# A change to a kernel

A Trainium2 kernel in raw Bass. Each change is traced through the code before it is run; then its result is given, and at the end why.

## The inputs

The reference program's inputs, by name, type and shape:

~~~text
x: float32 [16, 224, 512]
ctx_1024: float32 [16, 750, 512]
ctxb_2048x32: float32 [16, 750, 32]
g_xattn: float32 [1]
g_ffn: float32 [1]
L0_xattn_Wq: float32 [512, 512]
L0_xattn_bq: float32 [512]
L0_xattn_Wk: float32 [512, 512]
L0_xattn_bk: float32 [512]
L0_xattn_Wv: float32 [512, 512]
L0_xattn_bv: float32 [512]
L0_xattn_Wo: float32 [512, 512]
L0_xattn_bo: float32 [512]
L0_ffn_router_w: float32 [512, 16]
L0_ffn_wg_r: float32 [16, 512, 128]
L0_ffn_wu_r: float32 [16, 512, 128]
L0_ffn_wd_r: float32 [16, 128, 512]
L0_ffn_wg_s: float32 [2, 512, 256]
L0_ffn_wu_s: float32 [2, 512, 256]
L0_ffn_wd_s: float32 [2, 256, 512]
~~~

## The kernel

This version passes the check below. Parts that the changes do not touch are left out, as marked.

~~~python
from contextlib import ExitStack
import concourse.bass as bass
from concourse import mybir
F32 = mybir.dt.float32
F32R = mybir.dt.float32r
BF16 = mybir.dt.bfloat16
I32 = mybir.dt.int32
U32 = mybir.dt.uint32
ACT = mybir.ActivationFunctionType
ALU = mybir.AluOpType
AX = mybir.AxisListType
P = 128
B, L, D = 16, 224, 512
S, NF = 750, 32
H, DH = 16, 32
DC = D // P
HC = H // DC
QT, QW = 2, L // 2
KT, KW = 6, S // 6
# ... lines 20 to 24 left out
HALF_N = (512, S - 512)
HALF_K = (376, S - 376)
E_R = 16
TICKS = KT // 2 * HC
PHASES = KT // 2
PIECES = QT * H
ROWS = 3 * DH
SHIFTED = ROWS + 2
LOWEST = -3.4028234e38
# ... lines 34 to 40 stand in the diff
BANKS = 3
ITEMS = len(BODY)
BEFORE = len(SETUP) + len(FIRST) - ITEMS
def place(b, name):
    if not isinstance(b, int):
        return BEFORE + BODY.index(name)
    if b < 0:
        return SETUP.index(name)
    if b == 0:
        return len(SETUP) + FIRST.index(name)
# ... lines 51 to 63 left out
def attention_phase(nc, x, ctx_t, ctxb, g_xattn, wq, bq, wk, bk, wv, bv, wo, bo, router_w,
# ... lines 65 to 67 left out
    energy_dram = nc.dram_tensor("energy", (B, S), F32, kind="Internal").ap()
    gate_dram = nc.dram_tensor("gate", (B, S), F32, kind="Internal").ap()
    es = ExitStack()
    with es:
        def sb(name, shape, dt=F32):
            return es.enter_context(nc.sbuf_tensor(name, shape, dt))
        def ps(name, shape):
            return es.enter_context(nc.psum_tensor(name, shape, F32))
        def sem(name):
            return es.enter_context(nc.semaphore(name))
        wk_hi, wk_lo, wv_hi, wv_lo = (weights[:, i, :].rearrange("p (c n) -> p c n", c=DC) for i in range(4))
        wq_sb = sb("wq_sb", [P, DC, D])
        wo_sb = sb("wo_sb", [P, DC, D])
        with ExitStack() as last_use:
            raw = last_use.enter_context(nc.sbuf_tensor("shared_raw", [P, DC * (2 * MID_S + D)], F32))
        gu_raw = raw[:, 0:DC * 2 * MID_S].rearrange("p (c n) -> p c n", c=DC)
        d_raw = raw[:, DC * 2 * MID_S:].rearrange("p (c n) -> p c n", c=DC)
        ctx_raw = sb("ctx_raw", [P, DC, S])
        ctx_hi = sb("ctx_hi", [P, DC, S], F32R)
        sb("raw_end", [P, DC * (2 * MID_S + D - 2 * S)])
        ctx_lo = parts[:, 0:DC * S].rearrange("p (c s) -> p c s", c=DC)
# ... lines 89 to 94 stand in the diff
        q_stack = sb("q_stack", [P, H, L], F32R)
        v_sb = sb("v_sb", [P, KT, D])
        probs_t = sb("probs_t", [P, 2, HC, 2 * L])
        acc = sb("acc", [P, HC, L])
        x_in = sb("x_in", [QW, QT, D])
        x_res = sb("x_res", [QW, QT, D])
        xn_t = sb("xn_t", [P, DC, L])
        out_t = sb("out_t", [P, DC, L])
        rw_sb = sb("rw_sb", [P, DC, E_R])
        logit_sb = sb("logit_sb", [QW, QT, E_R])
        gate_b = sb("gate_b", [P, S])
        bo_t = sb("bo_t", [P, D])
# ... lines 107 to 110 left out
        bq_col = sb("bq_col", [P, DC])
        bk_col = sb("bk_col", [P, DC])
# ... lines 113 to 128 left out
        proj = [ps(f"proj{i}", [P, 512]) for i in range(BANKS)]
        pv = ps("pv", [P, 512])
        wk_in = sem("wk_in")
        wv_in = sem("wv_in")
        wq_in = sem("wq_in")
# ... lines 134 to 143 stand in the diff
        gate_ready = sem("gate_ready")
        tanh_ready = sem("tanh_ready")
        bvwo_done = sem("bvwo_done")
        bo_ready = sem("bo_ready")
# ... lines 148 to 150 left out
        gate_loaded = sem("gate_loaded")
# ... lines 152 to 158 left out
        q_stored = sem("q_stored")
# ... lines 160 to 165 left out
        ctx_lo_done = [sem(f"ctx_lo_done{r}") for r in range(2)]
# ... lines 167 to 192 left out
        Q_SET = 16 * 2 * 2
        TABS = 16 * 5
        KEY_N = len(KEYS)
        NORM_STEPS = 7
        PAIRS = HC // 2
        def stored_before(n, c):
            return n * (DC // 2) + c // 2
        def ticks(b, c, u):
            return b * DC * TICKS + c * TICKS + u
        def phases(b, c, p):
# ... lines 203 to 215 stand in the diff
            def in_register(value):
                return value if isinstance(value, int) else sp.snap(sp.to_reg(value))
            def wait_both(first, first_count, second, second_count):
                first_count, second_count = in_register(first_count), in_register(second_count)
# ... lines 220 to 227 left out
            def reload_raw(n, d):
                sp.wait_ge(ctx_lo_done[d % 2], (n - 1) * 2 + d // 2 + 1)
                load_raw(n, d)
            def load_gate(n):
                sp.dma_start(gate_b[:, :], gate_dram[bass.ds(n, 1), :].broadcast_to([P, S])).then_inc(gate_loaded, 16)
# ... lines 233 to 239 stand in the diff
                sp.wait_ge(lo_done, n * KEY_N + KEYS.index(f"K{c}b") + 1)
                for part, k_sb in enumerate((k_hi, k_lo)):
                    sp.dma_start(k_dram[bass.ds(n, 1), c, part, :, :, :].rearrange("a j p s -> (a j p) s"),
                                 k_sb[:, c % 2, :].bitcast(F32)).then_inc(k_stored[c % 2], 16)
            def load_stack(n, c, tiles_done=None):
                tiles_done = None if tiles_done is None else in_register(tiles_done)
                q_landed = in_register(Q_SET * (n * 2 + c // 2 + 1))
                k_landed = in_register(K_SET * (stored_before(n, c) + 1))
                if tiles_done is not None:
                    sp.wait_ge(st_done, tiles_done)
                sp.wait_ge(q_stored, q_landed)
                for rows, w in (((0, 2 * DH), (0, 2)), ((2 * DH, ROWS), (0, 1))):
                    sp.dma_start(q_stack[rows[0]:rows[1], c * HC:(c + 1) * HC, :].bitcast(F32),
                                 q_dram[bass.ds(n, 1), c, :, w[0]:w[1], :, :].rearrange("a j w p q -> (a w p) j q"))\
                        .then_inc(stacked[c], 16)
                sp.wait_ge(k_stored[c % 2], k_landed)
                for row, part in enumerate((0, 0, 1)):
                    sp.dma_start(k_stack[row * DH:(row + 1) * DH, c * HC:(c + 1) * HC, :].bitcast(F32),
                                 k_dram[bass.ds(n, 1), c, part, :, :, :].rearrange("a j p s -> (a p) j s"))\
                        .then_inc(stacked[c], 16)
            def store_x1(m, b):
                wait_both(proj_read[bank_of(b, "O0")], turn_of(b, "O0") + 1,
                          proj_read[bank_of(b, "O1")], turn_of(b, "O1") + 1)
                sp.dma_start(x1[bass.ds(m * L, L), :].rearrange("(t p) d -> p t d", p=QW), x_res[:, :, :])\
                    .then_inc(x1_stored, 16)
            def store_rows(m):
                sp.wait_ge(xn2_ready, m * QT + QT)
                sp.dma_start(xn_rows[bass.ds(m * L, L), :].rearrange("(t p) d -> p t d", p=QW), x_res[:, :, :])\
# ... lines 268 to 270 left out
                          proj_read[bank_of(b, "YT1")], turn_of(b, "YT1") + 1)
                sp.dma_start(xn_cols[bass.ds(m, 1), :, :, :].rearrange("a p c q -> p (a c) q"), xn_t[:, :, :])\
                    .then_inc(cols_stored, 16)
            def store_logits(m, b):
# ... lines 275 to 302 stand in the diff
            def batch(b, first, last):
                n = b + 1
                if not last:
                    if first:
                        sp.wait_ge(proj_done[bank_of(-1, "XT1")], turn_of(-1, "XT1") + 1)
# ... lines 308 to 313 left out
                load_stack(b, 3, None if first else ticks(b, 0, 0))
# ... lines 315 to 354 left out
        def _(pool):
            pool.memset(ident[:, :], 0.0).then_inc(consts, 1)
            pool.memset(minus_half[:, :], -0.5).then_inc(consts, 1)
            pool.memset(three_halves[:, :], 1.5).then_inc(consts, 1)
            pool.memset(zeros[:, :], 0.0).then_inc(consts, 1)
            pool.memset(ones_col[:, :], 1.0).then_inc(consts, 1)
            pool.wait_ge(consts, 5)
# ... lines 362 to 368 stand in the diff
            def norm_factor(p, normalized=None):
                def link(ins, n):
                    ins.then_inc(pool_chain, 1)
                    pool.wait_ge(pool_chain, p * NORM_STEPS + n)
# ... lines 373 to 377 left out
                link(nc.gpsimd.tensor_tensor(newton[:, :], newton[:, :], three_halves[0:QW, :], ALU.add), 5)
# ... lines 379 to 384 left out
            def ctx_remainder(n, d):
                pool.wait_ge(ctx_hi_done, n * DC + d + 1)
                remainder(ctx_lo[:, d, :], ctx_raw[:, d, :], ctx_hi[:, d, :]).then_inc(ctx_lo_done[d % 2], 1)
            def key_low(n, name):
                s, c, at, w = key_half(name)
                pool.wait_ge(hi_done, n * KEY_N + s + 1)
                remainder(k_lo[:, c % 2, at:at + w], fresh[:, s % 2, 0:w], k_hi[:, c % 2, at:at + w]).then_inc(lo_done, 1)
            def tiles(c, p, pair, k):
                return probs_t[0:KW, (c * PHASES + p) % 2, 2 * pair:2 * pair + 2, k * L:(k + 1) * L]
            def add_first(b, c, pair):
                if pair == 0 and not (isinstance(b, int) and b == 0 and c == 0):
                    pool.wait_ge(summed, b * DC + c)
                pool.wait_ge(exped, ticks(b, c, 2 * pair + 2))
                nc.gpsimd.tensor_tensor(acc[0:KW, 2 * pair:2 * pair + 2, :], tiles(c, 0, pair, 0), tiles(c, 0, pair, 1),
                                        ALU.add).then_inc(added, 1)
            def add_pair(b, c, p, pair):
                both = acc[0:KW, 2 * pair:2 * pair + 2, :]
                pool.wait_ge(exped, ticks(b, c, p * HC + 2 * pair + 2))
                pool.wait_ge(added, phases(b, c, p - 1) * PAIRS + pair + 1)
                nc.gpsimd.tensor_tensor(both, both, tiles(c, p, pair, 0), ALU.add).then_inc(half_added, 1)
# ... lines 405 to 423 stand in the diff
                    add_pair(b - 1, 3, 2, 1)
                add_first(b, 0, 0)
                if not last:
                    norm_factor(1 if first else 2 * b, None if first else (xn2_ready, (b - 1) * QT))
                add_first(b, 0, 1)
                if not last:
                    ctx_remainder(n, 0)
                add_pair(b, 0, 1, 0)
                if not last:
                    ctx_remainder(n, 2)
# ... lines 434 to 471 left out
                nc.gpsimd.tensor_tensor(x_res[:, :, :], x_res[:, :, :],
                                        bo_t[0:QW, :].unsqueeze(1).broadcast_to([QW, QT, D]), ALU.add).then_inc(res_ready, 1)
# ... lines 474 to 477 left out
                batch(b, False, False)
            batch(B - 1, False, True)
            add_pair(B - 1, 3, 2, 1)
# ... lines 481 to 488 stand in the diff
                    act.wait_ge(ctx_used, b * (DC - 1) + d + 1)
                elif b is not None:
                    act.wait_ge(proj_done[bank_of(b, "V5")], turn_of(b, "V5") + 1)
                act.activation(ctx_hi[:, d, :], ctx_raw[:, d, :], ACT.Copy).then_inc(ctx_hi_done, 1)
# ... lines 493 to 509 stand in the diff
                act.wait_ge(proj_done[bank], turn_of(b, f"V{kt}") + 1)
                if not (isinstance(n, int) and n == 0):
                    act.wait_ge(pv_done, phases(n - 1, DC - 1, kt // 2) + 1)
                act.activation(v_sb[0:KW, kt, :], proj[bank][0:KW, :], ACT.Copy).then_inc(proj_read[bank], 1)
            def copy_turned(b, name, t):
                bank = bank_of(b, name)
                act.wait_ge(proj_done[bank], turn_of(b, name) + 1)
                act.activation(xn_t[:, :, t * QW:(t + 1) * QW],
                               proj[bank][:, 0:DC * QW].rearrange("p (c q) -> p c q", c=DC), ACT.Copy)\
                    .then_inc(proj_read[bank], 1)
# ... lines 520 to 524 left out
            def exponential(b, c, u):
                act.wait_ge(st_done, ticks(b, c, u) + 1)
                p = u // HC
                if not (isinstance(b, int) and ticks(b, c, u) < 2 * HC):
                    if u % HC == 0:
                        act.wait_ge(pv_done, phases(b, c, p) - 1)
                    if u % 2 == 0:
                        act.wait_ge(added, (phases(b, c, p) - 2) * PAIRS + u % HC // 2 + 1)
                act.activation(probs_t[0:KW, (c * PHASES + p) % 2, u % HC, :], st[u % 2][0:KW, 0:2 * L], ACT.Exp)\
                    .then_inc(exped, 1)
            def shift_high(b, c, body):
# ... lines 536 to 539 left out
                act.activation(shift_rows[:, 0, :], proj[bank][0:HC * QT, 0:QW], ACT.Copy).then_inc(shift_hi_done, 1)
            def shared_high(i):
                c = i % DC
                if i < DC:
                    act.wait_ge(gu_in, 16)
                    act.activation(shared["gu_hi"][:, c, :], gu_raw[:, c, :], ACT.Copy).then_inc(shared_hi, 1)
                else:
                    act.wait_ge(d_in, 16)
                    act.activation(shared["d_hi"][:, c, :], d_raw[:, c, :], ACT.Copy).then_inc(shared_hi, 1)
            def place_shift(b, c, body):
                act.wait_ge(proj_read[bank_of(body, f"SH{c}")], turn_of(body, f"SH{c}") + 1)
                if not (isinstance(b, int) and b == 0):
                    act.wait_ge(st_done, ticks(b - 1, c, TICKS))
                for part in range(2):
                    act.dma_start(q_stack[ROWS + part:ROWS + part + 1, c * HC:(c + 1) * HC, :].bitcast(F32)
# ... lines 555 to 584 stand in the diff
                    exponential(b, 0, u)
                    if u == 3:
                        copy_values(b, 4, b)
                    if u == 5:
                        copy_values(b, 5, b)
                    if u == 8:
                        place_shift(b, 1, b)
                    if not last and u in (4, 6, 7, 8):
                        ctx_high(n, (4, 6, 7, 8).index(u), b)
# ... lines 594 to 667 left out
        def _(dve):
# ... lines 669 to 675 left out
            def norm_statistics(rows, p, base):
# ... lines 677 to 683 left out
                nc.vector.tensor_scalar(var_eps[:, :], moments[:, :, 1], EPS, None, ALU.add).then_inc(var_ready, 1)
# ... lines 685 to 697 left out
            def add_result(b, t, m):
# ... lines 699 to 702 left out
                nc.vector.scalar_tensor_tensor(x_res[:, t, :], proj[bank][0:QW, :], tanh_g[0:QW, :], x_res[:, t, :],
                                               ALU.mult, ALU.add).then_inc(proj_read[bank], 1)
            def ctx_remainder(n, d):
                dve.wait_ge(ctx_hi_done, n * DC + d + 1)
                nc.vector.tensor_tensor(ctx_lo[:, d, :], ctx_raw[:, d, :], ctx_hi[:, d, :].bitcast(F32), ALU.subtract)\
                    .then_inc(ctx_lo_done[d % 2], 1)
            def shared_low(i):
# ... lines 710 to 712 left out
                nc.vector.tensor_tensor(lo[:, c, :], raw[:, c, :], hi[:, c, :].bitcast(F32), ALU.subtract)\
                    .then_inc(shared_lo, 1)
            def query_low(n, i, b):
                bank = bank_of(b, f"Q{i}")
# ... lines 717 to 724 stand in the diff
                bank = bank_of(b, name)
                dve.wait_ge(proj_done[bank], turn_of(b, name) + 1)
                if not (isinstance(n, int) and n == 0 and s < 2):
                    dve.wait_ge(lo_done, n * KEY_N + s - 1)
                if s == 0:
                    dve.wait_ge(gate_loaded, n * 16 + 16)
                nc.vector.scalar_tensor_tensor(fresh[:, s % 2, 0:w], proj[bank][:, 0:w], bk_col[:, c:c + 1],
                                               gate_b[:, at:at + w], ALU.add, ALU.mult).then_inc(proj_read[bank], 1)
            def maximum(b, h, t):
                dve.wait_ge(scored, pieces(b, h, t) + 1)
                nc.vector.tensor_reduce(neg_max[:, h // HC % 2, h % HC, t:t + 1], score[0:QW, 0:S], axis=AX.X, op=ALU.max,
                                        negate=True).then_inc(maxed, 1)
# ... lines 737 to 741 left out
            def shift_low(b, c, body):
                bank = bank_of(body, f"SH{c}")
                dve.wait_ge(shift_hi_done, b * DC + c + 1)
                nc.vector.tensor_tensor(shift_rows[:, 1, :], proj[bank][0:HC * QT, 0:QW], shift_rows[:, 0, :].bitcast(F32),
                                        ALU.subtract).then_inc(proj_read[bank], 1)
            def normalize_output(b, c, base, body=None):
                dve.wait_ge(summed, b * DC + c + 1)
                if body is not None:
                    dve.wait_ge(proj_done[bank_of(body, "O1")], turn_of(body, "O1") + 1)
                links[0] += 1
                nc.vector.tensor_scalar(pv[:, 0:L], pv[:, 0:L], LOWEST, None, ALU.max).then_inc(dve_chain, 1)
                link(nc.vector.reciprocal(out_t[:, c, :], pv[:, L:2 * L]), base)
# ... lines 754 to 765 stand in the diff
            link(nc.vector.reciprocal(e_rec[0:B, :], e_max[0:B, :]))
            link(nc.vector.tensor_scalar(gate_b[0:B, :], gate_b[0:B, :], 1.0 / NF, e_rec[0:B, :], ALU.mult, ALU.mult))
# ... lines 768 to 791 stand in the diff
            for h in (HC, HC + 1):
                for t in range(QT):
                    maximum(0, h, t)
# ... lines 795 to 900 left out
        def _(pe):
            pe.wait_ge(consts, 6)
# ... lines 903 to 906 left out
            def turn_x(n, t, b):
# ... lines 908 to 912 left out
                ins.then_inc(proj_done[bank_of(b, f"XT{t}")], 1)
# ... lines 914 to 928 left out
            def project_q(i, b, steps):
                name = f"Q{i}"
                bank = take_proj(b, name) if steps[0] == 0 else proj[bank_of(b, name)]
                if steps[0] == 0 and i == 0:
                    for t in range(QT):
                        pe.wait_ge(proj_read[bank_of(b, f"XT{t}")], turn_of(b, f"XT{t}") + 1)
                for step in range(*steps):
                    k, d = divmod(step, DC)
                    c = 2 * i + k
                    ins = nc.tensor.matmul(bank[:, k * L:(k + 1) * L], wq_sb[:, d, c * P:(c + 1) * P], xn_t[:, d, :],
                                           start=(d == 0), stop=(d == DC - 1))
                if steps[1] == 2 * DC:
                    ins.then_inc(proj_done[bank_of(b, name)], 1)
            def project_k(n, name, b, chunks):
                _, c, at, w = key_half(name)
                bank = take_proj(b, name) if chunks[0] == 0 else proj[bank_of(b, name)]
                for d in range(*chunks):
                    if name == "K0a":
                        pe.wait_ge(ctx_lo_done[d % 2], n * 2 + d // 2 + 1)
                    for k, (wp, xp) in enumerate(((wk_hi, ctx_hi), (wk_hi, ctx_lo), (wk_lo, ctx_hi))):
                        ins = nc.tensor.matmul(bank[:, 0:w], wp[:, d, c * P:(c + 1) * P], xp[:, d, at:at + w],
                                               start=(d == 0 and k == 0), stop=(d == DC - 1 and k == 2))
                if chunks[1] == DC:
                    ins.then_inc(proj_done[bank_of(b, name)], 1)
            def project_v(kt, b, chunks):
                name = f"V{kt}"
                bank = take_proj(b, name) if chunks[0] == 0 else proj[bank_of(b, name)]
                for d in range(*chunks):
                    for k, (xp, wp) in enumerate(((ctx_hi, wv_hi), (ctx_hi, wv_lo), (ctx_lo, wv_hi))):
                        ins = nc.tensor.matmul(bank[0:KW, :], xp[:, d, kt * KW:(kt + 1) * KW], wp[:, d, :],
                                               start=(d == 0 and k == 0), stop=(d == DC - 1 and k == 2))
                    if kt == KT - 1 and d < DC - 1:
                        ins.then_inc(ctx_used, 1)
                if chunks[1] == DC:
                    ins.then_inc(proj_done[bank_of(b, name)], 1)
# ... lines 964 to 973 left out
            def score_rows(b, h, t):
                if h % HC == 0 and t == 0:
                    pe.wait_ge(stacked[h // HC], STACK_SET * (b + 1))
                if not (isinstance(b, int) and pieces(b, h, t) == 0):
                    pe.wait_ge(maxed, pieces(b, h, t))
                at = 0
                for w in HALF_N:
                    ins = nc.tensor.matmul(score[0:QW, at:at + w], q_stack[0:ROWS, h, t * QW:(t + 1) * QW],
                                           k_stack[0:ROWS, h, at:at + w], start=True, stop=True)
                    at += w
                ins.then_inc(scored, 1)
# ... lines 985 to 989 left out
            def turn_shift(b, c, body):
                bank = take_proj(body, f"SH{c}")
                pe.wait_ge(maxed, pieces(b, c * HC + HC, 0))
                nc.tensor.transpose(bank[0:HC * QT, 0:QW], neg_max[:, c % 2, :, :].rearrange("q j t -> q (j t)"),
                                    ident[0:QW, 0:QW]).then_inc(proj_done[bank_of(body, f"SH{c}")], 1)
            def score_columns(b, c, u):
# ... lines 996 to 1000 left out
                for k in range(2):
                    kt = u // HC * 2 + k
# ... lines 1003 to 1005 left out
            def attend(b, c, p):
# ... lines 1007 to 1009 left out
                if c == 0:
                    body = b if p == 2 else -1 if fixed and b == 0 else b - 1
                    for kt in (2 * p, 2 * p + 1):
                        pe.wait_ge(proj_read[bank_of(body, f"V{kt}")], turn_of(body, f"V{kt}") + 1)
                pe.wait_ge(exped, ticks(b, c, p * HC + HC))
                for k in range(2):
                    kt = 2 * p + k
                    for j in range(HC):
                        at = (c * HC + j) * DH
                        ins = nc.tensor.matmul(pv[j * DH:(j + 1) * DH, 0:L], v_sb[0:KW, kt, at:at + DH],
                                               probs_t[0:KW, (c * PHASES + p) % 2, j, k * L:(k + 1) * L],
                                               start=(kt == 0), stop=(kt == KT - 1))
                ins.then_inc(pv_done, 1)
            def sum_up(b, c):
                pe.wait_ge(added, phases(b, c, PHASES) * PAIRS)
                for j in range(HC):
                    ins = nc.tensor.matmul(pv[j * DH:(j + 1) * DH, L:2 * L], ones_col[0:KW, :], acc[0:KW, j, :],
                                           start=True, stop=True)
# ... lines 1028 to 1068 stand in the diff
                score_columns(b, 0, 0)
                next_scores(b, 6, 0)
                project_v(4, b, (0, 2))
                score_columns(b, 0, 1)
                project_v(4, b, (2, 3))
                next_scores(b, 6, 1)
                score_columns(b, 0, 2)
                project_v(4, b, (3, 4))
                project_v(5, b, (0, 1))
# ... lines 1078 to 1309 left out
def experts_phase(nc, x1, xn_rows, xn_cols, logits, g_ffn, w_gu, w_d, shared, out):
    y_slots = nc.dram_tensor("y_slots", (SLOT_TILES * P, D), F32, kind="Internal").ap()
    outer = ExitStack()
    with outer:
        def sb(name, shape, dt=F32):
            return outer.enter_context(nc.sbuf_tensor(name, shape, dt))
# ... lines 1316 to 1318 left out
        xc_in = outer.enter_context(nc.semaphore("xc_in"))
        xc_ready = outer.enter_context(nc.semaphore("xc_ready"))
# ... lines 1321 to 1324 left out
        total_stored = outer.enter_context(nc.semaphore("total_stored_h"))
        y_stored = [outer.enter_context(nc.semaphore(f"y_stored{k}")) for k in range(ASTEP)]
        inner = ExitStack()
        with inner:
            def sbi(name, shape, dt=F32):
                return inner.enter_context(nc.sbuf_tensor(name, shape, dt))
# ... lines 1331 to 1337 left out
            routed_in = inner.enter_context(nc.semaphore("routed_in"))
            down_in = inner.enter_context(nc.semaphore("down_in"))
            index_ready = inner.enter_context(nc.semaphore("index_ready"))
            gathered = [inner.enter_context(nc.semaphore(f"gathered{k}")) for k in range(ASTEP)]
# ... lines 1342 to 1354 left out
def slot_work(nc):
    with ExitStack() as es:
        def sb(name, shape, dt=F32):
            return es.enter_context(nc.sbuf_tensor(name, shape, dt))
        return {
            "logit": sb("logit", [QW, NTK, E_R]),
            "before": sb("before", [QW, P]),
# ... lines 1362 to 1375 left out
def head_and_slots(nc, x1, xn_rows, xn_cols, logits, g_ffn, w_gu, w_d, shared, gu_sb, d_sb, ident2, routed_in, down_in,
# ... lines 1377 to 1379 left out
    with es:
        def sb(name, shape, dt=F32):
            return es.enter_context(nc.sbuf_tensor(name, shape, dt))
        def ps(name):
            return es.enter_context(nc.psum_tensor(name, [P, 512], F32))
        def sem(name):
            return es.enter_context(nc.semaphore(name))
        SC = MID_S // P
        LOADS = 4
        logit, before, ones, slot_iota, slot_iota_h, probs2, picked, any_pick, slot_e, key, run_t, row_hot, in_tile, full, passed = (
            work[name] for name in ("logit", "before", "ones", "slot_iota", "slot_iota_h", "probs2", "picked", "any_pick",
                                    "slot_e", "key", "run_t", "row_hot", "in_tile", "full", "passed"))
# ... lines 1392 to 1531 left out
        def _(act):
            def columns_high(g, d):
# ... lines 1534 to 1536 left out
                act.activation(xc_hi[:, d, :], xc[:, d, :], ACT.Copy).then_inc(columns_hi, 1)
# ... lines 1538 to 1542 left out
            def hidden_high(g, j):
# ... lines 1544 to 1546 left out
                act.activation(hid_hi[:, j, :], hid_s[:, j % 2, :], ACT.Copy).then_inc(hid_hi_done, 1)
# ... lines 1548 to 1589 left out
        def _(dve):
# ... lines 1591 to 1608 left out
            def finish(g):
                dve.wait_ge(total_in, 16 * (g + 1))
                for t in range(GT):
                    dve.wait_ge(down_done, GT * g + t + 1)
                    nc.vector.scalar_tensor_tensor(total[:, t, :], down_bank[t][0:QW, :], tanh_g2[0:QW, :], total[:, t, :],
                                                   ALU.mult, ALU.add).then_inc(total_ready, 1)
# ... lines 1615 to 1636 left out
            nc.vector.tensor_tensor(probs2[:, :, :], logit[:, :, :], by_expert(top[:, :]), ALU.subtract).then_inc(shifted, 1)
# ... lines 1638 to 1734 left out
            nc.vector.scalar_tensor_tensor(slot_token[:, :], table[:, 0:SLOT_TILES], float(QW), table_low[:, :],
                                           ALU.mult, ALU.add).then_inc(slots_done, 1)
# ... lines 1737 to 1805 left out
def split_columns(nc, dve, xc, xc_parts, chain, at, xc_ready, chunks=range(DC)):
    high, low = xc_parts[:, 0, :, :], xc_parts[:, 1, :, :]
    ahead = 0
    for n, d in enumerate(chunks):
        while ahead < min(n + 2, len(chunks)):
            nc.vector.tensor_copy(high[:, chunks[ahead], :], xc[:, chunks[ahead], :]).then_inc(chain, 1)
            ahead += 1
        dve.wait_ge(chain, at + n + 1)
        nc.vector.tensor_tensor(low[:, d, :], xc[:, d, :], high[:, d, :].bitcast(F32), ALU.subtract).then_inc(xc_ready, 1)
def routed_experts(nc, xn_rows, xn_cols, y_slots, gu_sb, d_sb, ident2, slot_token, tile_expert, prev_expert,
# ... lines 1816 to 1818 left out
    with es:
        def sb(name, shape, dt=F32):
            return es.enter_context(nc.sbuf_tensor(name, shape, dt))
        def ps(name):
            return es.enter_context(nc.psum_tensor(name, [P, 512], F32))
        def sem(name):
            return es.enter_context(nc.semaphore(name))
# ... lines 1826 to 1853 left out
        def _(pool):
            pool.memset(spare[:, :], 0.0).then_inc(spare_set, 1)
            pool.wait_ge(spare_set, 1)
            def take_waits(n):
                nc.gpsimd.tensor_tensor(spare[:, n:n + 1], spare[:, 7:8], spare[:, 7:8], ALU.add).then_inc(spare_set, 1)
# ... lines 1859 to 1885 left out
        def _(act):
            def copy_y(q, k, i, first):
# ... lines 1888 to 1892 left out
                act.activation(y_sb[:, k, :], y_bank[k % 2][:, :], ACT.Copy).then_inc(y_copied, 1)
# ... lines 1894 to 2002 left out
def shared_and_combine(nc, x1, xn_cols, y_slots, shared, tanh_g2, weight, slot_i, xc, xc_parts, xc_in, xc_ready,
                       total_stored, y_stored, out):
    es = ExitStack()
    with es:
        def sb(name, shape, dt=F32):
            return es.enter_context(nc.sbuf_tensor(name, shape, dt))
        def ps(name):
            return es.enter_context(nc.psum_tensor(name, [P, 512], F32))
        def sem(name):
            return es.enter_context(nc.semaphore(name))
# ... lines 2013 to 2080 left out
        def _(pool):
            pool.memset(spare2[:, :], 0.0).then_inc(spare_set2, 1)
            pool.wait_ge(spare_set2, 1)
            def take_waits(n):
                nc.gpsimd.tensor_tensor(spare2[:, n:n + 1], spare2[:, 7:8], spare2[:, 7:8], ALU.add).then_inc(spare_set2, 1)
# ... lines 2086 to 2114 left out
        def _(dve):
# ... lines 2116 to 2122 left out
            def light(l, t):
# ... lines 2124 to 2127 left out
                nc.vector.scalar_tensor_tensor(total_l[:, l, t, :], routed_l[:, l, t, 0, :], weight[:, 0, at:at + 1],
                                               total_l[:, l, t, :], ALU.mult, ALU.add).then_inc(light_chain, 1)
# ... lines 2130 to 2134 left out
            for g in range(HEAVY):
# ... lines 2136 to 2164 left out
                for t in range(GT):
                    dve.wait_ge(routed_used, GT * g + t + 1)
                    dve.wait_ge(down_done, PRE4["down_done"] + GT * g + t + 1)
                    nc.vector.scalar_tensor_tensor(total[:, t, :], down_bank[t][0:QW, :], tanh_g2[0:QW, :], total[:, t, :],
                                                   ALU.mult, ALU.add).then_inc(bank_read, 1)
# ... lines 2170 to 2226 left out
def program(nc, x, ctx_t, ctxb, g_xattn, wq, bq, wk, bk, wv, bv, wo, bo,
# ... lines 2228 to 2233 left out
    with memory:
        weights = memory.enter_context(nc.sbuf_tensor("weights", [P, 4, DC * D], F32R))
# ... lines 2236 to 2246 left out
~~~

## The check

Each version is built for the chip and then run in the instruction-level simulator with its race detector on. The run must end, and the outputs must be finite and agree with the reference within bounds. A version can fail by a data race, a semaphore race, a deadlock, NaN or inf, wrong values, a read of memory that it has not written, or a refusal by the build. The simulator fills memory that was never written with NaN and refuses most reads of bytes that still belong to an earlier tile.

## Change 1, to the kernel above

~~~diff
--- before.py
+++ after.py
@@ -34,7 +34,7 @@
 BODY = ("V4", "V5", "O0", "SH1", "O1", "XT0", "XT1", "K0a", "Q0", "K0b", "SH2", "Q1", "K1a",
         "K1b", "K2a", "K2b", "K3a", "SH3", "K3b", "YT0", "YT1", "LG", "V0", "V1", "SH0", "V2", "V3")
 OF_LAST = ("O0", "O1", "YT0", "YT1", "LG")
-SETUP = ("XT0", "XT1", "K0a", "Q0", "K0b", "Q1", "K1a", "K1b", "K2a", "K2b", "K3a", "K3b", "V0", "V1", "V2", "V3", "SH0")
+SETUP = ("XT0", "XT1", "Q0", "Q1", "V0", "V1", "K0a", "K0b", "K1a", "K1b", "K2a", "K2b", "K3a", "K3b", "V2", "SH0", "V3")
 FIRST = tuple(i for i in BODY if i not in OF_LAST)
 LAST = ("V4", "V5", "O0", "SH1", "O1", "SH2", "SH3", "YT0", "YT1", "LG")
 KEYS = ("K0a", "K0b", "K1a", "K1b", "K2a", "K2b", "K3a", "K3b")
@@ -89,6 +89,8 @@
         fresh = sb("fresh", [P, 2, HALF_K[0]])
         k_hi = sb("k_hi", [P, 2, S], F32R)
         k_lo = sb("k_lo", [P, 2, S], F32R)
+        with ExitStack() as first_use:
+            ctxb_sb = first_use.enter_context(nc.sbuf_tensor("ctxb_sb", [ROWS, B * S * NF // ROWS], F32))
         k_stack = sb("k_stack", [P, H, S], F32R)
         q_hi = sb("q_hi", [P, 2, L], F32R)
         q_lo = sb("q_lo", [P, 2, L], F32R)
@@ -134,10 +136,13 @@
         bias_in = sem("bias_in")
         tabs_in = sem("tabs_in")
         energy_summed = sem("energy_summed")
-        ctxb_in = sem("ctxb_in")
+        ctxb_in = [sem(f"ctxb_in{i}") for i in range(2)]
+        ones_in = sem("ones_in")
         consts = sem("consts")
-        w_hi = sem("w_hi")
-        w_lo = sem("w_lo")
+        wk_lo_done = sem("wk_lo_done")
+        wk_hi_done = sem("wk_hi_done")
+        wv_hi_done = sem("wv_hi_done")
+        wv_lo_done = sem("wv_lo_done")
         energy_out = sem("energy_out")
         energy_in = sem("energy_in")
         gate_out = sem("gate_out")
@@ -203,13 +208,19 @@
             return b * DC * PHASES + c * PHASES + p
         def pieces(b, h, t):
             return b * PIECES + h * QT + t
-        flat_v = v_sb[:, :, :].rearrange("p k n -> p (k n)")
+        def query_parts(n, i):
+            if isinstance(n, int) and n == 0 and i == 1:
+                return k_hi[:, 1, 0:2 * L].rearrange("p (k q) -> p k q", k=2), k_lo[:, 1, 0:2 * L].rearrange("p (k q) -> p k q", k=2)
+            return q_hi, q_lo
         flat_p = probs_t[:, :, :, :].rearrange("p r j q -> p (r j q)")
-        ENERGY_ROWS = B * S * NF // (KT * D)
-        ENERGY_EACH = KT * D // NF
+        ENERGY_ROWS = ROWS
+        ENERGY_EACH = B * S // ENERGY_ROWS
+        ENERGY_HALVES = ((0, ENERGY_EACH // 2), (ENERGY_EACH // 2, ENERGY_EACH))
+        ONES_H = H // 4
         wk_tmp = flat_p[:, 0:DC * D].rearrange("p (c n) -> p c n", c=DC)
         wv_tmp = v_sb[:, 0:DC, :]
         energy_sb = out_t[0:ENERGY_ROWS, 0, 0:ENERGY_EACH]
+        ones_rows = k_stack[ROWS:SHIFTED, :, :].bitcast(F32)
         block = es.enter_context(nc.Block())
         @block.sync
         def _(sp):
@@ -233,7 +244,7 @@
             def store_q(n, i, b):
                 sp.wait_ge(proj_read[bank_of(b, f"Q{i}")], turn_of(b, f"Q{i}") + 1)
                 for k in range(2):
-                    for part, q_sb in enumerate((q_hi, q_lo)):
+                    for part, q_sb in enumerate(query_parts(n, i)):
                         sp.dma_start(q_dram[bass.ds(n, 1), 2 * i + k, :, part, :, :].rearrange("a j p q -> (a j) p q"),
                                      q_sb[:, k, :].bitcast(F32)).then_inc(q_stored, 16)
             def store_k(n, c):
@@ -275,28 +286,28 @@
                 sp.wait_ge(proj_read[bank_of(b, "LG")], turn_of(b, "LG") + 1)
                 sp.dma_start(logits[:, bass.ds(m * QT, QT), :], logit_sb[:, :, :]).then_inc(logits_stored, 16)
             load_x(0)
-            sp.dma_start(flat_v[0:ENERGY_ROWS, :],
-                         ctxb.rearrange("b s f -> (b s f)").rearrange("(p k) -> p k", p=ENERGY_ROWS)).then_inc(ctxb_in, 16)
-            sp.dma_start(wk_tmp, wk.rearrange("(c p) n -> p c n", p=P)).then_inc(wk_in, 16)
+            ctxb_rows = ctxb.rearrange("b s f -> (b s f)").rearrange("(p k) -> p k", p=ENERGY_ROWS)
+            for i, (start, end) in enumerate(ENERGY_HALVES):
+                sp.dma_start(ctxb_sb[:, start * NF:end * NF], ctxb_rows[:, start * NF:end * NF]).then_inc(ctxb_in[i], 16)
+            sp.dma_start(bq_col[:, :], bq).then_inc(bias_in, 16)
+            sp.dma_start(bk_col[:, :], bk).then_inc(bias_in, 16)
+            sp.dma_start(wq_sb[:, :, :], wq.rearrange("(c p) n -> p c n", p=P)).then_inc(wq_in, 16)
             for d in range(DC):
                 load_raw(0, d)
-            sp.dma_start(wq_sb[:, :, :], wq.rearrange("(c p) n -> p c n", p=P)).then_inc(wq_in, 16)
-            sp.wait_ge(energy_summed, 1)
-            sp.dma_start(energy_dram.rearrange("b s -> (b s)").rearrange("(p k) -> p k", p=ENERGY_ROWS),
-                         energy_sb).then_inc(energy_out, 16)
-            sp.dma_start(bq_col[:, :], bq).then_inc(bias_in, 16)
-            sp.dma_start(bk_col[:, :], bk).then_inc(bias_in, 16)
             sp.dma_start(wv_tmp, wv.rearrange("(c p) n -> p c n", p=P)).then_inc(wv_in, 16)
+            sp.dma_start(wk_tmp, wk.rearrange("(c p) n -> p c n", p=P)).then_inc(wk_in, 16)
+            store_q(0, 0, -1)
+            sp.wait_ge(q_stored, Q_SET)
+            store_q(0, 1, -1)
+            sp.wait_ge(gate_loaded, 16)
+            for i in range(1, 4):
+                sp.dma_start(ones_rows[:, i * ONES_H:(i + 1) * ONES_H, :], ones_rows[:, 0:ONES_H, :]).then_inc(ones_in, 16)
             sp.dma_start(bv_col[:, :], bv).then_inc(tabs_in, 16)
             sp.dma_start(g_col[:, :], g_xattn.rearrange("(a n) -> a n", a=1).broadcast_to([P, 1])).then_inc(tabs_in, 16)
             sp.dma_start(bo_t[:, :], bo.rearrange("(a n) -> a n", a=1).broadcast_to([P, D])).then_inc(tabs_in, 16)
             sp.dma_start(rw_sb[:, :, :], router_w.rearrange("(c p) e -> p c e", p=P)).then_inc(tabs_in, 16)
             sp.dma_start(wo_sb[:, :, :], wo.rearrange("(c p) n -> p c n", p=P)).then_inc(tabs_in, 16)
-            store_q(0, 0, -1)
-            store_k(0, 0)
-            load_stack(0, 0)
-            store_q(0, 1, -1)
-            for c in (1, 2):
+            for c in range(DC - 1):
                 store_k(0, c)
                 load_stack(0, c)
             store_k(0, 3)
@@ -362,7 +373,7 @@
             pool.affine_select(out=ident[:, :], in_=ident[:, :], compare_op=ALU.not_equal, fill=1.0,
                                base=0, pattern=[[-1, P]], channel_multiplier=1).then_inc(consts, 1)
             pool.wait_ge(consts, 6)
-            pool.memset(k_stack[ROWS:SHIFTED, 0:H // 2, :].bitcast(F32), 1.0).then_inc(consts, 1)
+            pool.memset(ones_rows[:, 0:ONES_H, :], 1.0).then_inc(consts, 1)
             pool.wait_ge(consts, 7)
             def remainder(lo, full, hi):
                 return nc.gpsimd.tensor_tensor(lo, full, hi.bitcast(F32), ALU.subtract)
@@ -405,19 +416,8 @@
                 pool.wait_ge(half_added, (b * DC + c) * 2 * PAIRS + (p - 1) * PAIRS + pair + 1)
                 nc.gpsimd.tensor_tensor(both, both, tiles(c, p, pair, 1), ALU.add).then_inc(added, 1)
             norm_factor(0)
-            pool.wait_ge(w_hi, 1)
-            remainder(wk_lo[:, :, :], wk_tmp, wk_hi[:, :, :]).then_inc(w_lo, 1)
-            ctx_remainder(0, 0)
-            ctx_remainder(0, 2)
-            pool.wait_ge(ctx_lo_done[0], 2)
-            pool.memset(k_stack[ROWS:SHIFTED, H // 2:H, :].bitcast(F32), 1.0).then_inc(consts, 1)
-            pool.wait_ge(consts, 8)
-            for i, name in enumerate(KEYS):
+            for name in KEYS:
                 key_low(0, name)
-                if i == 1:
-                    pool.wait_ge(w_hi, 2)
-                if 1 <= i < 1 + DC:
-                    remainder(wv_lo[:, i - 1, :], wv_tmp[:, i - 1, :], wv_hi[:, i - 1, :]).then_inc(w_lo, 1)
             def batch(b, first, last):
                 n = b + 1
                 if not first:
@@ -481,8 +481,6 @@
             norm_factor(2 * B - 1)
         @block.scalar
         def _(act):
-            act.wait_ge(energy_out, 16)
-            act.dma_start(gate_b[0:B, :], energy_dram).then_inc(energy_in, 16)
             def ctx_high(n, d, b=None):
                 act.wait_ge(raw_in[d], 16 * (n + 1))
                 if b is not None and d < DC - 1:
@@ -493,17 +491,19 @@
             def query_high(n, i, b):
                 bank = bank_of(b, f"Q{i}")
                 act.wait_ge(proj_done[bank], turn_of(b, f"Q{i}") + 1)
-                if not (isinstance(n, int) and n == 0 and i == 0):
+                if not (isinstance(n, int) and n == 0):
                     act.wait_ge(q_stored, Q_SET * (n * 2 + i))
                 for k in range(2):
                     c = 2 * i + k
-                    ins = act.activation(q_hi[:, k, :], proj[bank][:, k * L:(k + 1) * L], ACT.Identity, bias=bq_col[:, c:c + 1])
+                    ins = act.activation(query_parts(n, i)[0][:, k, :], proj[bank][:, k * L:(k + 1) * L], ACT.Identity, bias=bq_col[:, c:c + 1])
                 ins.then_inc(q_hi_done, 1)
             def key_high(n, name, b):
                 s, c, at, w = key_half(name)
                 act.wait_ge(proj_read[bank_of(b, name)], turn_of(b, name) + 1)
                 if not (isinstance(n, int) and n == 0 and c < 2):
                     act.wait_ge(k_stored[c % 2], K_SET * stored_before(n, c))
+                elif c == 1:
+                    act.wait_ge(q_stored, Q_SET * 2)
                 act.activation(k_hi[:, c % 2, at:at + w], fresh[:, s % 2, 0:w], ACT.Copy).then_inc(hi_done, 1)
             def copy_values(n, kt, b):
                 bank = bank_of(b, f"V{kt}")
@@ -555,30 +555,42 @@
                                   .rearrange("r j q -> r (j q)"), shift_rows[:, part, :].bitcast(F32)).then_inc(shift_in, 16)
             normalize(x_in, 0, xn_ready, 0)
             normalize(x_in, 1, xn_ready, 0)
+            for t in range(QT):
+                copy_turned(-1, f"XT{t}", t)
+            act.wait_ge(energy_summed, 2)
+            act.dma_start(energy_dram.rearrange("b s -> (b s)").rearrange("(p k) -> p k", p=ENERGY_ROWS),
+                          energy_sb).then_inc(energy_out, 16)
             ctx_high(0, 0)
             ctx_high(0, 1)
-            for t in range(QT):
-                copy_turned(-1, f"XT{t}", t)
+            act.wait_ge(energy_out, 16)
+            act.dma_start(gate_b[0:B, :], energy_dram).then_inc(energy_in, 16)
+            act.wait_ge(bias_in, 32)
+            query_high(0, 0, -1)
+            ctx_high(0, 2)
+            ctx_high(0, 3)
+            query_high(0, 1, -1)
+            act.wait_ge(wv_in, 16)
+            for d in range(DC):
+                act.activation(wv_hi[:, d, :], wv_tmp[:, d, :], ACT.Copy).then_inc(wv_hi_done, 1)
             act.wait_ge(gate_ready, 1)
             act.dma_start(gate_dram, gate_b[0:B, :]).then_inc(gate_out, 16)
+            act.wait_ge(wk_in, 16)
+            for d in range(DC):
+                act.activation(wk_hi[:, d, :], wk_tmp[:, d, :], ACT.Copy).then_inc(wk_hi_done, 1)
             act.wait_ge(gate_out, 16)
             act.dma_start(gate_b[:, :], gate_dram[0:1, :].broadcast_to([P, S])).then_inc(gate_loaded, 16)
-            ctx_high(0, 2)
-            ctx_high(0, 3)
-            act.wait_ge(bias_in, 32)
-            key_high(0, "K0a", -1)
-            query_high(0, 0, -1)
-            key_high(0, "K0b", -1)
-            query_high(0, 1, -1)
-            key_high(0, "K1a", -1)
+            for kt in range(2):
+                copy_values(0, kt, -1)
+            for name in KEYS[:4]:
+                key_high(0, name, -1)
             act.wait_ge(tabs_in, TABS)
             act.activation(tanh_g[:, :], g_col[:, :], ACT.Tanh).then_inc(tanh_ready, 1)
-            for name in KEYS[3:]:
+            for name in KEYS[4:]:
                 key_high(0, name, -1)
-            for kt in range(4):
-                copy_values(0, kt, -1)
             shift_high(0, 0, -1)
             place_shift(0, 0, -1)
+            for kt in (2, 3):
+                copy_values(0, kt, -1)
             def batch(b, first, last):
                 n = b + 1
                 for u in range(TICKS):
@@ -717,8 +729,9 @@
                 dve.wait_ge(q_hi_done, n * 2 + i + 1)
                 for k in range(2):
                     c = 2 * i + k
-                    ins = nc.vector.scalar_tensor_tensor(q_lo[:, k, :], proj[bank][:, k * L:(k + 1) * L], bq_col[:, c:c + 1],
-                                                         q_hi[:, k, :].bitcast(F32), ALU.add, ALU.subtract)
+                    high, low = query_parts(n, i)
+                    ins = nc.vector.scalar_tensor_tensor(low[:, k, :], proj[bank][:, k * L:(k + 1) * L], bq_col[:, c:c + 1],
+                                                         high[:, k, :].bitcast(F32), ALU.add, ALU.subtract)
                 ins.then_inc(proj_read[bank], 1)
             def gate_keys(n, name, b):
                 s, c, at, w = key_half(name)
@@ -754,12 +767,17 @@
                 nc.vector.scalar_tensor_tensor(out_t[:, c, :], out_t[:, c, :], 0.0, pv[:, 0:L], ALU.max, ALU.mult)\
                     .then_inc(normed, 1)
             input_statistics(0, 0, 0)
-            dve.wait_ge(ctxb_in, 16)
-            nc.vector.tensor_reduce(energy_sb, flat_v[0:ENERGY_ROWS, :].rearrange("p (t f) -> p t f", f=NF),
-                                    axis=AX.X, op=ALU.add, apply_absolute_value=True).then_inc(energy_summed, 1)
-            dve.wait_ge(wk_in, 16)
-            nc.vector.tensor_copy(wk_hi[:, :, :], wk_tmp).then_inc(w_hi, 1)
-            ctx_remainder(0, 1)
+            for i, (start, end) in enumerate(ENERGY_HALVES):
+                dve.wait_ge(ctxb_in[i], 16)
+                nc.vector.tensor_reduce(energy_sb[:, start:end],
+                                        ctxb_sb[:, start * NF:end * NF].rearrange("p (t f) -> p t f", f=NF),
+                                        axis=AX.X, op=ALU.add, apply_absolute_value=True).then_inc(energy_summed, 1)
+            for d in (0, 1):
+                ctx_remainder(0, d)
+            dve.wait_ge(bias_in, 32)
+            query_low(0, 0, -1)
+            for d in (2, 3):
+                ctx_remainder(0, d)
             dve.wait_ge(energy_in, 16)
             link(nc.vector.tensor_reduce(e_max[0:B, :], gate_b[0:B, :], axis=AX.X, op=ALU.max))
             link(nc.vector.tensor_scalar(e_max[0:B, :], e_max[0:B, :], 1.0 / NF, 1e-8, ALU.mult, ALU.add))
@@ -768,24 +786,31 @@
             link(nc.vector.tensor_scalar(gate_b[0:B, :], gate_b[0:B, :], THRESHOLD, 1.0 - GATE_LOW, ALU.is_gt, ALU.mult))
             nc.vector.tensor_scalar(gate_b[0:B, :], gate_b[0:B, :], GATE_LOW, SCORE_SCALE, ALU.add, ALU.mult)\
                 .then_inc(gate_ready, 1)
-            ctx_remainder(0, 3)
-            dve.wait_ge(wv_in, 16)
-            nc.vector.tensor_copy(wv_hi[:, :, :], wv_tmp).then_inc(w_hi, 1)
-            dve.wait_ge(bias_in, 32)
-            gate_keys(0, "K0a", -1)
-            query_low(0, 0, -1)
-            gate_keys(0, "K0b", -1)
+            for d in range(DC):
+                dve.wait_ge(wv_hi_done, d + 1)
+                nc.vector.tensor_tensor(wv_lo[:, d, :], wv_tmp[:, d, :], wv_hi[:, d, :].bitcast(F32), ALU.subtract)\
+                    .then_inc(wv_lo_done, 1)
             query_low(0, 1, -1)
-            gate_keys(0, "K1a", -1)
-            gate_keys(0, "K1b", -1)
+            for d in range(DC):
+                dve.wait_ge(wk_hi_done, d + 1)
+                nc.vector.tensor_tensor(wk_lo[:, d, :], wk_tmp[:, d, :], wk_hi[:, d, :].bitcast(F32), ALU.subtract)\
+                    .then_inc(wk_lo_done, 1)
+            for name in KEYS[:4]:
+                gate_keys(0, name, -1)
+            gate_keys(0, "K2a", -1)
+            gate_keys(0, "K2b", -1)
             dve.wait_ge(tabs_in, TABS)
             dve.wait_ge(bvwo_done, 1)
             dve.wait_ge(tanh_ready, 1)
             link(nc.vector.tensor_tensor(bo_t[:, :], pv[:, :], bo_t[:, :], ALU.add))
             nc.vector.tensor_scalar(bo_t[:, :], bo_t[:, :], tanh_g[:, :], None, ALU.mult).then_inc(bo_ready, 1)
-            for name in KEYS[4:]:
-                gate_keys(0, name, -1)
-            for h in range(HC):
+            maximum(0, 0, 0)
+            maximum(0, 0, 1)
+            gate_keys(0, "K3a", -1)
+            maximum(0, 1, 0)
+            maximum(0, 1, 1)
+            gate_keys(0, "K3b", -1)
+            for h in range(2, HC):
                 for t in range(QT):
                     maximum(0, h, t)
             shift_low(0, 0, -1)
@@ -1028,41 +1053,50 @@
                 ins.then_inc(summed, 1)
             for t in range(QT):
                 turn_x(0, t, -1)
-            pe.wait_ge(w_lo, 1)
-            project_k(0, "K0a", -1, (0, 4))
             pe.wait_ge(wq_in, 16)
-            project_q(0, -1, (0, 8))
-            project_k(0, "K0b", -1, (0, 4))
-            project_q(1, -1, (0, 8))
+            for i in range(2):
+                project_q(i, -1, (0, 8))
+            for d in range(DC):
+                pe.wait_ge(ctx_lo_done[d % 2], d // 2 + 1)
+                pe.wait_ge(wv_lo_done, d + 1)
+                project_v(0, -1, (d, d + 1))
+            project_v(1, -1, (0, 4))
+            for d in range(DC):
+                pe.wait_ge(wk_lo_done, d + 1)
+                project_k(0, "K0a", -1, (d, d + 1))
+            for name in ("K0b", "K1a", "K1b", "K2a", "K2b"):
+                project_k(0, name, -1, (0, 4))
             pe.wait_ge(tabs_in, TABS)
             for i in range(DC):
                 ins = nc.tensor.matmul(pv[:, :], bv_col[:, i:i + 1].broadcast_to([P, P]), wo_sb[:, i, :],
                                        start=(i == 0), stop=(i == DC - 1))
             ins.then_inc(bvwo_done, 1)
-            for name in KEYS[2:]:
-                project_k(0, name, -1, (0, 4))
+            pe.wait_ge(ones_in, 16 * 3)
             score_rows(0, 0, 0)
-            pe.wait_ge(w_lo, 1 + DC)
-            project_v(0, -1, (0, 2))
+            project_k(0, "K3a", -1, (0, 2))
             score_rows(0, 0, 1)
-            project_v(0, -1, (2, 4))
+            project_k(0, "K3a", -1, (2, 4))
             score_rows(0, 1, 0)
-            project_v(1, -1, (0, 2))
+            project_k(0, "K3b", -1, (0, 2))
             score_rows(0, 1, 1)
-            project_v(1, -1, (2, 4))
+            project_k(0, "K3b", -1, (2, 4))
             score_rows(0, 2, 0)
-            project_v(2, -1, (0, 2))
+            project_v(2, -1, (0, 1))
             score_rows(0, 2, 1)
-            project_v(2, -1, (2, 4))
+            project_v(2, -1, (1, 2))
             score_rows(0, 3, 0)
-            project_v(3, -1, (0, 2))
+            project_v(2, -1, (2, 3))
             score_rows(0, 3, 1)
-            project_v(3, -1, (2, 4))
             turn_shift(0, 0, -1)
-            for h in (4, 5):
-                for t in range(QT):
-                    score_rows(0, h, t)
-            pe.wait_ge(consts, 8)
+            project_v(2, -1, (3, 4))
+            project_v(3, -1, (0, 1))
+            score_rows(0, 4, 0)
+            project_v(3, -1, (1, 2))
+            score_rows(0, 4, 1)
+            project_v(3, -1, (2, 3))
+            score_rows(0, 5, 0)
+            project_v(3, -1, (3, 4))
+            score_rows(0, 5, 1)
             pe.wait_ge(bo_ready, 1)
             def batch(b, first, last):
                 n = b + 1
~~~

### Trace

1. Hunks in order.
 - SETUP is reordered: `Q0`, `Q1`, `V0`, `V1` now precede the keys, and `V2`, `SH0`, `V3` close it.
 - `ctxb_sb` [96, 4000] is allocated in a scope that ends before `k_stack`.
 - Semaphores: `ctxb_in` becomes two, `ones_in` is new, and `w_hi`/`w_lo` become four.
 - `query_parts` sends batch 0's second query half into `k_hi`/`k_lo` slot 1. Energy has 96 rows of 125. `ones_rows` is `k_stack` rows 96 and 97.
 - SP: loads reordered, `store_q` moved earlier, ones spread by three DMAs.
 - Pool: one memset of ones, and weight and setup context remainders dropped.
 - ACT: makes `wv_hi`, `wk_hi` and issues the energy store; key copies gain `q_stored`.
 - DVE: two reductions, all weight and setup context remainders, new order.
 - PE: new order, waits on `wv_lo_done`, `wk_lo_done`, `ones_in`.

2. Does SETUP agree with PE's issue order? PE issues XT0, XT1, Q0, Q1, V0, V1, K0a, K0b, K1a, K1b, K2a, K2b, K3a, K3b, then V2's first chunk, then `turn_shift` (SH0) before V2's last chunk, then V3. That is SETUP's order. Both lists hold 17 names, so `BEFORE` and FIRST's places stay. The body of `bank_of` is left out; taking places in rotation over `BANKS = 3`: bank 0 has XT0, Q1, K0a, K1b, K3a, SH0; bank 1 has XT1, V0, K0b, K2a, K3b, V3; bank 2 has Q0, V1, K1a, K2b, V2. Open V2 and SH0 are in different banks.

3. Energy shapes. 16·750·32 / 96 = 4000 floats per row; 125 sums of 32. Halves are 0–62 and 62–125, so columns 0–1984 and 1984–4000 are covered. `energy_sb` is `out_t[0:96, 0, 0:125]`, inside 224. Each load has its own semaphore with 16; ACT waits `energy_summed` 2, both from DVE. All bytes of the store are written.

4. `ctxb_sb` lies under `k_stack`, assuming the scoped allocation reuses space: 16,000 bytes under 48,000, so no growth. Could a stack load overwrite it early? `load_stack` writes rows 0–95 after SP's `sp.wait_ge(gate_loaded, 16)`. That follows ACT's DMA, after `gate_ready`, after `energy_in`, after `energy_summed` 2. The reductions have finished. Pool's early memset touches partitions 96 and 97, and `ctxb_sb` stops at 95, so they are disjoint.

5. Ones. Pool writes heads 0–3; DMAs i = 1, 2, 3 write 4–7, 8–11, 12–15 from 0–3. SP has no direct wait on `consts` 7. Is the memset ordered before the DMA? Pool waits `consts` 7 and only then runs `norm_factor(0)`. ACT's `normalize` uses that factor (its waiting lines are left out) before anything that leads to `gate_loaded`. The chain through ACT orders them. PE waits 48, the total of the three, before the first score, so removing `consts` 8 loses nothing. The Trainium skill's DMA page says only the full increment means the data landed; 48 is full.

6. Query parts. `k_hi[:, 1, 0:448]` fits in 750 and splits into two of 224. `query_high(0,1)` writes it, `query_low` reads it and writes `k_lo`; `store_q(0,1)` waits `proj_read` of Q1, then reads the same views. Who overwrites? `key_high` for K1a waits `q_stored` 128 = 2·64, the whole of both sets. Pool's `key_low` for K1a waits `hi_done` 3, after that. K0 uses slot 0. The K1b copy follows on ACT. `sp.wait_ge(q_stored, Q_SET)` between the stores keeps 64 from being met by the second set. For n = 1 the views return to `q_hi`, and `query_high` waits 128 there. That reuse is closed.

7. `wv_tmp` is `v_sb[:, 0:4]`, and `copy_values(0, 0)` overwrites part of it. ACT waits `proj_done` of V0; PE has waited `wv_lo_done` 1..4 in V0's four trips, so DVE's reads of all four chunks are over, and those followed ACT's own reads through `wv_hi_done`. `wk_tmp` lies in `probs_t`: K0a takes `wk_lo_done` 1..4, and the first exponential waits `st_done`, later on PE. No reader is left.

8. Context remainders: DVE now makes d = 0..3. `ctx_lo_done[0]` gets d 0 and 2, `[1]` gets 1 and 3. V0 waits `d // 2 + 1` per chunk: 1, 1, 2, 2. The weight parts for V1 and later K names are covered by PE's earlier waits. Batch-1 Pool remainders follow `ctx_hi_done` 5, which needs `ctx_used` 1 and hence the end of these reads. No increments mix.

9. Deadlock, early part. SP issues all loads through `wk` without a printed wait. PE: XT, then Q0 and Q1 after ACT's copies. ACT: energy store, ctx 0 and 1, gate load, Q0 high. DVE: remainders 0 and 1, Q0 low, 2 and 3, gate. ACT's ctx 2 and 3 wait only on raw loads; Q1 high needs PE only. Then `wv_hi`, `gate_ready`, `wk_hi`, broadcast. DVE meanwhile makes `wv_lo`, Q1 low, `wk_lo`. V1 in bank 2 needs Q0 read; K0a in bank 0 needs Q1 read by DVE, which precedes `wk_lo`. ACT copies V0 and V1 before keys, freeing banks 1 and 2 for K0b and K1a.

10. Deadlock, keys. DVE's K2a waits `lo_done` 3, K2b waits 4. Those need ACT's K1a and K1b, thus `q_stored` 128, which SP reaches after Q1 low. ACT's tanh waits only `TABS`, which SP issues after `gate_loaded`; 5·16 = 80. SP's `store_k(0,0)` wants `lo_done` 2. DVE next waits `bvwo_done`; PE reaches it after K2b, whose bank needs K1a read, already done.

11. Score interleave. PE: score 0, K3a first half, score 1 (needs `maxed` 1), K3a second half, score 2 (needs 2). DVE: maxima 0, 1, then K3a, which needs K3a done before score 2, and `lo_done` 5 from K2a's chain through `k_stored[0]`. Maxima 2, 3, then K3b, after `lo_done` 6. PE goes on with score 4 at `maxed` 4. `turn_shift` waits 8, all from DVE's h 0..3. ACT's `shift_high` needs SH0, DVE's `shift_low` needs ACT, and PE's score 9 waits `maxed` 9, behind `shift_low`. No edge returns. V3 needs K3b read, already done. Moving V2 and V3 copies after `place_shift` is harmless: nobody ahead needs them.

12. `gate_b` and `pv`: the broadcast into `gate_b` follows `gate_out` 16; DVE's K0a waits `gate_loaded` 16. `pv` is read for `bo_t` before `bo_ready`, and PE waits that before the batch.

13. Legality: ACT copies into F32R weights from SBUF; DVE's low query takes one PSUM tensor. Pool has no PSUM operand here. The removed waits on `w_hi`/`w_lo` went with their producers.

14. Weighing: no fault was found in the printed lines. Riskiest is the query half in `k_hi`/`k_lo` slot 1, closed by `act.wait_ge(q_stored, Q_SET * 2)`; next is `ctxb_sb` under `k_stack`, closed by `sp.wait_ge(gate_loaded, 16)`. What remains open is left-out lines such as `normalize` and `take_proj`. The forecast is a pass.

Verdict before the run: it passes the check (chance of passing: 83 in 100).

### Result

The version passed the check. It also gave the right result on a Trainium2 chip.

## Why change 1 passed

A near version failed with a semaphore race:

~~~text
SemaphoreRace: SP (I-87) waits for semaphore $138 q_stored >= 64, which can be met by SP (I-65) (incremented it to 16), SP (I-66) (incremented it to 32), SP (I-67) (incremented it to 48), SP (I-68) (incremented it to 64) and also by SP (I-70) (incremented it to 80), SP (I-71) (incremented it to 96), SP (I-72) (incremented it to 112), SP (I-73) (incremented it to 128): on hardware the wait may pass after either.
~~~

From that version to this one:

~~~diff
--- before.py
+++ after.py
@@ -298,4 +298,5 @@
             sp.dma_start(wk_tmp, wk.rearrange("(c p) n -> p c n", p=P)).then_inc(wk_in, 16)
             store_q(0, 0, -1)
+            sp.wait_ge(q_stored, Q_SET)
             store_q(0, 1, -1)
             sp.wait_ge(gate_loaded, 16)
~~~

The place most easily broken is `q_stored`, one semaphore for both query halves. The change moves `store_q(0, 1, -1)` up beside `store_q(0, 0, -1)`; each issues four DMAs adding 16, so `Q_SET` is 64. `load_stack(0, 0)` later waits `q_stored` at 64·(0·2 + 0 + 1) = 64, meaning the first set has landed.

With all eight DMAs in flight, partial increments of the second set can fill that count. The near version, without the wait between the stores, fails so: its message lists I-65 to I-68 (16 to 64) and I-70 to I-73 (80 to 128) as able to meet the wait at I-87. In that version the only printed SP wait on `q_stored` is `sp.wait_ge(q_stored, q_landed)` in `load_stack`. Here `sp.wait_ge(q_stored, Q_SET)` stops SP from issuing the second set until the first has fully landed.

The deciding rule is the Trainium skill's DMA page: two DMAs in flight sharing a semaphore may let a wait pass before the earlier data has landed. The message agrees. In the kernel before the change, `load_stack(0, 0)` stood between the two stores, and its own wait at 64 separated them. Whether the near version reads stale `q_dram` on a chip is not run.

The reuse of `k_hi` and `k_lo` slot 1 is held by `act.wait_ge(q_stored, Q_SET * 2)`, 128, all eight increments.

The trace in hindsight. The forecast was right. Step 6 decided it: it read `sp.wait_ge(q_stored, Q_SET)` as keeping 64 from being met by the second set, exactly what the near version shows, and closed the slot reuse with the wait at 128. Steps 2, 5, 9 and 14 rested partly on left-out lines: `bank_of` and `take_proj`, `normalize`, `load_raw`. The pass shows that the simulator found no fault in the bank assignment, in the ordering of the memset before the three ones DMAs, or in the place of `ctxb_sb`; it does not show the left-out lines themselves. The chip run gave the right result.

To carry over. When a reordering puts two groups of DMA stores that add to one semaphore next to each other, check that a later wait for the first group's count cannot be filled by the second, and find the full-count wait that separates their issue.
